# A change to a kernel

A Trainium2 kernel in raw Bass. Each change is traced through the code before it is run; then its result is given, and at the end why.

## The inputs

From the reference program:

~~~python
kernel_name = 'mk_adj_resnorm_d4_adj_r2_55eff1'
~~~

The reference program's inputs, by name, type and shape:

~~~text
x: float32 [128, 128, 256]
adj: float32 [128, 128, 128]
L0_gnn_W1: float32 [512, 256]
L0_gnn_b1: float32 [512]
L0_gnn_gamma: float32 [512]
L0_gnn_beta: float32 [512]
L0_gnn_W2: float32 [256, 512]
L0_gnn_b2: float32 [256]
L1_gnn_W: float32 [256, 512]
L2_gnn_W1: float32 [256, 256]
L2_gnn_b1: float32 [256]
L2_gnn_W2: float32 [256, 256]
L2_gnn_b2: float32 [256]
L2_gnn_W3: float32 [256, 256]
L2_gnn_b3: float32 [256]
L3_gnn_kernel: float32 [256, 256]
~~~

## The kernel

This version passes the check below. Parts that the changes do not touch are left out, as marked.

~~~python
from contextlib import ExitStack
import concourse.bass as bass
from concourse import mybir
F32 = mybir.dt.float32
F32R = mybir.dt.float32r
ALU = mybir.AluOpType
ACT = mybir.ActivationFunctionType
AX_X = mybir.AxisListType.X
LN_EPS = 1e-5
DEG_EPS = 1e-6
TINY = 1.1754944e-38
LAG = dict(prep=-1, G=0, Tr=0, Gx=0,
           R=1, P=1, GP=1,
           x1=2, xT=2, XAB=2, AXB=2,
           x2=3, Ax2=3, H1=3, H1W=3, H2=3,
           H2W=4, AP3=4, Ax3=4, TK=4,
           F=5)
BANK = dict(R=0, Ax2=0, Tr=0, GP=0, H1=1, Gx=1, XAB=2, AXB=2, TK=2, H2=3, xT=4, P=4,
            H2W=6, H1W=6, G=7, AP3=7, Ax3=7)
BANKS = 8
FILL = 3
def build(nc, x, adjT, w1T, w2T, wab, v1, v2, v3, wk, columns, rows, eye, out):
    NP, C, GP_, D = x.shape
    DH = w1T.shape[2]
    KD, KH = D // C, DH // C
    assert (C, GP_, D, DH) == (128, 2, 256, 512) and NP % 2 == 0 and NP > 8
    END = NP + LAG["F"]
    with ExitStack() as ctx:
        def sb(name, shape, dt=F32):
            return ctx.enter_context(nc.sbuf_tensor(name, [C, *shape], dt))
        def hi_lo(name, shape):
            return [sb(f"{name}_hi", shape, F32R), sb(f"{name}_lo", shape, F32R)]
        def sem(name):
            return ctx.enter_context(nc.semaphore(name))
        psum = ctx.enter_context(nc.psum_tensor("psum", [C, BANKS, 512], F32))
# ... lines 36 to 46 left out
        RING = 4
        x_in = sb("x_in", [RING, 2, D])
        at_in = sb("at_in", [RING, 2, C])
        HT = sb("HT", [2, C])
        ht_count, be, be_inv = sb("ht_count", [2]), sb("be", [2]), sb("be_inv", [2])
        BH = sb("BH", [2, C + 1])
        dn_max, dn_inv, dinv = sb("dn_max", [2]), sb("dn_inv", [2]), sb("dinv", [2])
        Gd = sb("Gd", [2, C])
        GT = [sb(f"GT{b}", [2, C]) for b in range(2)]
        gx = hi_lo("gx", [KD, 2, C])
        r_f, r_s = sb("r_f", [KH, 2, C]), hi_lo("r", [KH, 2, C])
        sq, sq2, sq1 = sb("sq", [KH, 2, C]), sb("sq2", [2, 2, C]), sb("sq1", [2, C])
        h_mean2, h_var = sb("h_mean2", [2]), sb("h_var", [2])
        h_veps, h_std, h_rstd = sb("h_veps", [2]), sb("h_std", [2]), sb("h_rstd", [2])
        p_f = sb("p_f", [2, D])
        xb = sb("xb", [2, D])
        A = [hi_lo(f"A{b}", [2, C]) for b in range(RING)]
        A_f = [sb(f"A{b}_f", [2, C]) for b in range(RING)]
        degm, rdeg = sb("degm", [2]), sb("rdeg", [2])
        x1 = sb("x1", [2, D])
        x1T = hi_lo("x1T", [KD, 2, C])
# ... lines 68 to 81 left out
            def __init__(self, name):
                self.s = sb(f"{name}_s", [2, D])
                self.st, self.mv = sb(f"{name}_st", [2, 6]), sb(f"{name}_mv", [2, 2])
                self.std, self.rstd = sb(f"{name}_std", [2]), sb(f"{name}_rstd", [2])
                self.shift, self.shifted = sb(f"{name}_shift", [2]), sem(f"{name}_shifted")
                self.summed, self.stats = sem(f"{name}_summed"), sem(f"{name}_stats")
                self.varied, self.rooted = sem(f"{name}_varied"), sem(f"{name}_rooted")
                self.inverted, self.done = sem(f"{name}_inverted"), sem(f"{name}_done")
        n1, n2, n3, n4 = Norm("n1"), Norm("n2"), Norm("n3"), Norm("n4")
# ... lines 91 to 102 left out
        pe_did = {s: sem(f"pe_{s}") for s in BANK}
# ... lines 104 to 107 left out
        w_made, gt_made, gx_hi, gx_lo = (sem(s) for s in ("w_made", "gt_made", "gx_hi", "gx_lo"))
        r_relu, r_hi = [sem(f"r_relu{j}") for j in range(2)], [sem(f"r_hi{j}") for j in range(2)]
        r_lo = [sem(f"r_lo{j}") for j in range(2)]
        sq_made, sq_half, sq_sum = sem("sq_made"), sem("sq_half"), sem("sq_sum")
        hm2, hv, hve, hstd, hrstd = (sem(s) for s in ("h_mean2", "h_var", "h_veps", "h_std", "h_rstd"))
        deg_max, deg_inv = sem("deg_max"), sem("deg_inv")
        p_made, xb_made = sem("p_made"), sem("xb_made")
        a_hi, a_lo, a_copied = sem("a_hi"), sem("a_lo"), sem("a_copied")
        x1T_hi, x1T_lo = sem("x1T_hi"), sem("x1T_lo")
        xa_out, xbw_hi, xbw_lo = sem("xa_out"), sem("xbw_hi"), sem("xbw_lo")
        agg_made = sem("agg_made")
        x2c_made = sem("x2c_made")
        ax2_hi, ax2_lo = sem("ax2_hi"), sem("ax2_lo")
# ... lines 121 to 125 left out
        def begun(pair):
            return pair >= 0
        def upto(pair):
            return min(pair, NP - 1) + 1
        def first(n, j):
            return n == j
        def active(stage, n):
            return 0 <= n - LAG[stage] < NP
        def bank(stage, pair):
            if stage == "Tr" and pair in (1, 2):
                return 3
            if stage == "GP" and pair == 0:
                return 2
            if stage == "xT" and pair == 0:
                return 6
            return BANK[stage]
        def steps(fill, body):
            fill()
            for n in range(FILL, END):
                body(n, n)
        def at_count(p, k):
            return 16 * (p // RING + 1)
        def f(ap):
            return ap.bitcast(F32)
        def bc(ap, shape, axis):
            return ap.unsqueeze(axis).to_broadcast(shape)
        block = ctx.enter_context(nc.Block())
        @block.sync
        def _(sp):
            def load(pair):
                sp.dma_start(at_in[:, pair % RING], adjT[pair]).then_inc(at_loaded[pair % RING], 16)
                sp.dma_start(x_in[:, pair % RING], x[pair]).then_inc(x_loaded[pair % RING], 16)
            def input_free(p):
                sp.wait_ge(pe_did["Gx"], upto(p))
                sp.wait_ge(xb_made, upto(p))
                sp.wait_ge(pe_did["G"], upto(p))
                sp.wait_ge(w_made, upto(p))
                sp.wait_ge(a_copied, upto(p))
                sp.wait_ge(a_lo, upto(p))
            def fill():
                sp.dma_start(at_in[:, 0], adjT[0]).then_inc(at_loaded[0], 16)
                sp.dma_start(ident[:], eye).then_inc(eye_loaded, 16)
                sp.dma_start(columns_s[:], columns).then_inc(columns_loaded, 16)
                sp.dma_start(x_in[:, 0], x[0]).then_inc(x_loaded[0], 16)
                for h in range(2):
                    sp.dma_start(w2T_f[h], w2T[:, 2 * h:2 * h + 2]).then_inc(w2_loaded, 16)
                for h in range(2):
                    half = slice(h * 2 * C, (h + 1) * 2 * C)
                    sp.dma_start(w1T_f[:, :, half], w1T[:, :, half]).then_inc(w1_loaded[h], 16)
                load(1)
                sp.dma_start(rows_b[:], rows.partition_broadcast(C)).then_inc(rows_loaded, 16)
                for kk in range(KD):
                    sp.dma_start(wab_f[kk], wab[:, kk]).then_inc(wab_loaded, 16)
                load(2)
                for dst, src in ((v_f[0], v1), (v_f[1], v2), (v_f[2], v3), (wk_f, wk)):
                    sp.dma_start(dst, src).then_inc(v_loaded, 16)
                load(3)
                input_free(0)
                load(4)
            def body(n, k):
                if n + 2 < NP:
                    input_free(n - 2)
                    load(n + 2)
                if active("F", n):
                    p = n - LAG["F"]
                    sp.wait_ge(n4.done, upto(p))
                    sp.dma_start(out[p], x4[p % 2][:]).then_inc(stored[p % 2], 16)
# ... lines 193 to 196 left out
        def _(pe):
            ALL = slice(None)
            def mm(o, a, b, start, stop):
                return pe.matmul(o, a, b, start=start, stop=stop)
            def product(o, terms, start=True, stop=True):
                for t, (a, b) in enumerate(terms):
                    mm(o, a[0], b[0], start and t == 0, False)
                    mm(o, a[0], b[1], False, False)
                    last = mm(o, a[1], b[0], False, stop and t == len(terms) - 1)
                return last
            def part(s, *idx):
                return [s[0][idx], s[1][idx]]
            def cols(m):
                return slice(m * C, (m + 1) * C)
            def propagate_T(stage, state, adj):
                for m in range(KD):
                    for g in range(2):
                        last = mm(psum[:, BANK[stage], (2 * m + g) * C:(2 * m + g + 1) * C],
                                  state[:, g, cols(m)], adj[:, g, :], True, True)
                last.then_inc(pe_did[stage], 1)
            def weigh(stage, stateT, w):
                for g in range(2):
                    last = product(psum[:, BANK[stage], g * D:(g + 1) * D],
                                   [(part(stateT, ALL, m, g), part(w, ALL, m)) for m in range(KD)])
                last.then_inc(pe_did[stage], 1)
            def G(n, k):
                p = n
                pe.wait_ge(bh_made, upto(p))
                pe.wait_ge(w_made, upto(p))
                if begun(p - 5):
                    pe.wait_ge(ax3_lo, upto(p - 5))
                for g in range(2):
                    last = mm(psum[:, BANK["G"], g * (C + 1):(g + 1) * (C + 1)], HT[:, g, :], BH[:, g, :],
                              True, True)
                last.then_inc(pe_did["G"], 1)
            def Tr(n, k):
                p = n
                if first(n, 0):
# ... lines 235 to 240 left out
                for g in range(2):
                    last = pe.transpose(psum[:, bank("Tr", p), cols(g)], Gd[:, g, :], ident[:])
                last.then_inc(pe_did["Tr"], 1)
            def Gx(n, k):
                p = n
                pe.wait_ge(gt_made, upto(p))
                pe.wait_ge(x_loaded[k % RING], at_count(p, k))
                if first(n, 1) or first(n, 2):
                    pe.wait_ge(r_relu[0], upto(p - 1))
                if begun(n - 3):
                    pe.wait_ge(h1_relu, upto(n - 3))
                propagate_T("Gx", x_in[:, k % RING], GT[k % 2])
# ... lines 253 to 267 left out
            def P(n, k):
# ... lines 269 to 271 left out
                if begun(n - 2):
                    if not first(n, 2):
                        pe.wait_ge(x1T_lo, upto(n - 2))
                    pe.wait_ge(p_made, upto(n - 2))
                for h in range(2):
                    pe.wait_ge(r_lo[h], upto(p))
# ... lines 278 to 281 left out
                pe.wait_ge(sq_sum, upto(p))
                for g in range(2):
                    last = mm(psum[:, BANK["P"] + g, D + 2:D + 3], sq1[:, g, :], ones[:, 0:1], True, True)
                last.then_inc(pe_did["P"], 1)
            def GP(n, k):
                p = n - 1
                pe.wait_ge(p_made, upto(p))
                if not first(n, 1):
                    pe.wait_ge(gt_made, upto(n))
                for g in range(2):
                    last = mm(psum[:, bank("GP", p), g * D:(g + 1) * D], GT[(k - 1) % 2][:, g, :],
                              p_f[:, g, :], True, True)
                last.then_inc(pe_did["GP"], 1)
            def xT(n, k):
                p = n - 2
                pe.wait_ge(n1.done, upto(p))
                if not first(n, 2):
                    pe.wait_ge(p_made, upto(p))
                for m in range(KD):
                    for g in range(2):
                        last = pe.transpose(psum[:, bank("xT", p), (2 * m + g) * C:(2 * m + g + 1) * C],
                                            x1[:, g, cols(m)], ident[:])
                last.then_inc(pe_did["xT"], 1)
            def XAB(n, k):
# ... lines 306 to 309 left out
                    pe.wait_ge(h2_relu, upto(n - 4))
                if begun(n - 5):
                    pe.wait_ge(tk_relu, upto(n - 5))
                if first(n, 2):
                    pe.wait_ge(wab_lo, KD)
                    pe.wait_ge(n1.summed, upto(p))
                    pe.wait_ge(gt_made, upto(n))
                for g in range(2):
                    last = product(psum[:, BANK["XAB"] + g, :],
                                   [(part(x1T, ALL, m, g), part(wab_s, ALL, m)) for m in range(KD)])
                last.then_inc(pe_did["XAB"], 1)
            def AXB(n, k):
                p = n - 2
                pe.wait_ge(xbw_hi, upto(p))
                pe.wait_ge(xbw_lo, upto(p))
                pe.wait_ge(a_hi, upto(p))
                pe.wait_ge(a_lo, upto(p))
                for g in range(2):
                    last = product(psum[:, BANK["AXB"] + g, 0:D + 2],
                                   [(part(A[(k - 2) % RING], ALL, g), part(xbw, ALL, g))])
                last.then_inc(pe_did["AXB"], 1)
            def Ax2(n, k):
                p = n - 3
                pe.wait_ge(n2.done, upto(p))
                pe.wait_ge(a_copied, upto(p))
                pe.wait_ge(r_relu[1], upto(n - 1))
                propagate_T("Ax2", x2, A_f[(k - 3) % RING])
            def H1(n, k):
                p = n - 3
                pe.wait_ge(ax2_hi, upto(p))
                pe.wait_ge(ax2_lo, upto(p))
                pe.wait_ge(r_relu[0], upto(n - 1))
                if first(n, 3):
                    pe.wait_ge(v_lo, 4)
                for m in range(KD):
                    last = product(psum[:, BANK["H1"], m * 2 * C:(m + 1) * 2 * C],
                                   [(part(v_s[0], ALL, kk, cols(m)), part(ax2, ALL, kk)) for kk in range(KD)])
                last.then_inc(pe_did["H1"], 1)
            def H1W(n, k):
                p = n - 3
                pe.wait_ge(h1_hi, upto(p))
                pe.wait_ge(h1_lo, upto(p))
                if begun(n - 4):
                    pe.wait_ge(h2w_lo, upto(n - 4))
                weigh("H1W", h1_s, v_s[1])
            def H2(n, k):
                p = n - 3
                pe.wait_ge(h1w_out, upto(p))
                if begun(n - 2):
                    pe.wait_ge(agg_made, upto(n - 2))
                propagate_T("H2", h1w, A_f[(k - 3) % RING])
            def H2W(n, k):
                p = n - 4
                pe.wait_ge(h2_hi, upto(p))
                pe.wait_ge(h2_lo, upto(p))
                pe.wait_ge(h1w_out, upto(p))
                weigh("H2W", h2_s, v_s[2])
            def AP3(n, k):
                p = n - 4
                pe.wait_ge(h2w_hi, upto(p))
                pe.wait_ge(h2w_lo, upto(p))
                pe.wait_ge(gd_made, upto(n))
                for g in range(2):
                    last = product(psum[:, BANK["AP3"], g * D:(g + 1) * D],
                                   [(part(A[(k - 4) % RING], ALL, g), part(h2w, ALL, g))])
                last.then_inc(pe_did["AP3"], 1)
            def Ax3(n, k):
                p = n - 4
                pe.wait_ge(n3.done, upto(p))
                propagate_T("Ax3", x3, A_f[(k - 4) % RING])
            def TK(n, k):
                p = n - 4
                pe.wait_ge(ax3_hi, upto(p))
                pe.wait_ge(ax3_lo, upto(p))
                pe.wait_ge(agg_made, upto(n - 2))
                weigh("TK", ax3, wk_s)
            def w2_columns():
                pe.wait_ge(w2_scaled, KH)
                for m in range(KH):
                    last = mm(psum[:, 2, 0:D], ones[:], w2g[:, m, :], m == 0, m == KH - 1)
                last.then_inc(w2_sums, 1)
            def betaW_rows():
                pe.wait_ge(beta_made, KH)
                for m in range(KH):
                    last = mm(psum[:, 3, 0:D], beta_b[:, m, :], w2T_f[m // 2][:, m % 2], m == 0, m == KH - 1)
                last.then_inc(betaW_sums, 1)
            def fill():
                G(0, 0)
                Tr(0, 0)
                Gx(0, 0)
                w2_columns()
                R(1, 1)
                G(1, 1)
                Tr(1, 1)
                Gx(1, 1)
                P(1, 1)
                betaW_rows()
                R(2, 2)
                GP(1, 1)
                G(2, 2)
                P(2, 2)
                xT(2, 2)
                Tr(2, 2)
                Gx(2, 2)
                XAB(2, 2)
                GP(2, 2)
                AXB(2, 2)
            def body(n, k):
# ... lines 418 to 439 left out
                if active("H1W", n):
                    H1W(n, k)
                if active("Ax3", n):
                    Ax3(n, k)
                if active("Gx", n):
                    Gx(n, k)
                if active("GP", n):
                    GP(n, k)
                if active("H2", n):
                    H2(n, k)
                if active("TK", n):
                    TK(n, k)
            steps(fill, body)
        @block.scalar
        def _(act):
            def copy(o, i):
                return act.activation(o, i, ACT.Copy)
            def split_hi(stage, dst, signal, p, used):
                act.wait_ge(pe_did[stage], upto(p))
                if begun(p - 1):
                    act.wait_ge(used, upto(p - 1))
                copy(dst[0][:].rearrange("p a b -> p (a b)") if len(dst[0].shape) == 3 else
                     dst[0][:].rearrange("p a b c -> p (a b c)"),
                     psum[:, bank(stage, p), 0:2 * D]).then_inc(signal, 1)
            def root(nm, p):
                act.wait_ge(nm.varied, upto(p))
                if begun(p - 1):
                    act.wait_ge(nm.inverted, upto(p - 1))
                act.activation(nm.std[:], nm.mv[:, :, 1], ACT.Sqrt, bias=eps_c[:, 0:1]).then_inc(nm.rooted, 1)
            def apply(nm, p, dst):
                act.wait_ge(nm.shifted, upto(p))
                for g in range(2):
                    last = act.activation(dst[:, g, :], nm.s[:, g, :], ACT.Identity,
                                          scale=nm.rstd[:, g:g + 1], bias=nm.shift[:, g:g + 1])
                last.then_inc(nm.done, 1)
            def relu_out(stage, m, dst, bias, extra=0):
                return act.activation(dst[:, m].rearrange("p g c -> p (g c)"),
                                      psum[:, BANK[stage] + extra, (m % 2) * 2 * C:(m % 2 + 1) * 2 * C],
                                      ACT.Relu, bias=bias[:, m:m + 1])
            def relu_r(n, k, h):
                p = n - 1
                if h == 0:
                    act.wait_ge(pe_R0, upto(p))
                    if first(n, 1):
                        act.wait_ge(w1_lo, 2)
                    if begun(p - 1):
                        act.wait_ge(sq_made, upto(p - 1))
                        act.wait_ge(r_lo[1], upto(p - 1))
                else:
                    act.wait_ge(pe_did["R"], upto(p))
                for m in (2 * h, 2 * h + 1):
                    last = relu_out("R", m, r_f, b1_c, 1 - h)
                last.then_inc(r_relu[h], 1)
            def round_r(n, k, h):
                p = n - 1
                act.wait_ge(r_relu[h], upto(p))
                if begun(p - 1):
                    act.wait_ge(pe_did["P"], upto(p - 1))
                copy(r_s[0][:, 2 * h:2 * h + 2], r_f[:, 2 * h:2 * h + 2]).then_inc(r_hi[h], 1)
            def square_r(n, k):
                p = n - 1
                act.wait_ge(r_relu[1], upto(p))
                if begun(p - 1):
                    act.wait_ge(sq_half, upto(p - 1))
                act.activation(sq[:], r_f[:], ACT.Square).then_inc(sq_made, 1)
            def copy_A(n, k):
                p = n - 1
                act.wait_ge(at_loaded[(k - 1) % RING], at_count(p, k - 1))
                if begun(n - 5):
                    act.wait_ge(pe_did["Ax3"], upto(n - 5))
                copy(A[(k - 1) % RING][0][:], at_in[:, (k - 1) % RING]).then_inc(a_hi, 1)
                copy(A_f[(k - 1) % RING][:], at_in[:, (k - 1) % RING]).then_inc(a_copied, 1)
            def copy_GT(n, k):
                p = n
                act.wait_ge(pe_did["Tr"], upto(p))
                if begun(p - 2):
                    act.wait_ge(pe_did["GP"], upto(p - 2))
                copy(GT[k % 2][:].rearrange("p a b -> p (a b)"),
                     psum[:, bank("Tr", p), 0:2 * C]).then_inc(gt_made, 1)
            def split_gx(n, k):
                split_hi("Gx", gx, gx_hi, n, pe_did["R"])
            def split_x1T(n, k):
                split_hi("xT", x1T, x1T_hi, n - 2, pe_did["XAB"])
            def square_mean(n, k):
                b = BANK["P"]
                act.wait_ge(pe_did["P"], upto(n - 1))
                act.activation(h_mean2[:], psum[:, b:b + 2, D], ACT.Square, scale=1.0 / DH).then_inc(hm2, 1)
            def root_h(n, k):
                act.wait_ge(hve, upto(n - 1))
                act.activation(h_std[:], h_veps[:], ACT.Sqrt).then_inc(hstd, 1)
            def out_XAB(n, k):
                p = n - 2
                act.wait_ge(pe_did["XAB"], upto(p))
                if begun(p - 1):
                    act.wait_ge(pe_did["AXB"], upto(p - 1))
                b = BANK["XAB"]
                copy(xbw[0][:, :, 0:D], psum[:, b:b + 2, D:2 * D]).then_inc(xbw_hi, 1)
                if begun(p - 1):
                    act.wait_ge(agg_made, upto(p - 1))
                copy(xa[:], psum[:, b:b + 2, 0:D]).then_inc(xa_out, 1)
            def weight_column(n, k):
                q = n + 1
                act.wait_ge(at_loaded[(k + 1) % RING], at_count(q, k + 1))
                if begun(n):
                    act.wait_ge(pe_did["G"], upto(n))
                copy(BH[:, :, C:C + 1], at_in[:, (k + 1) % RING, :, 0:1]).then_inc(w_made, 1)
            def split_w1(h):
                half = slice(h * 2 * C, (h + 1) * 2 * C)
                act.wait_ge(w1_loaded[h], 16)
                copy(w1T_s[0][:, :, half], w1T_f[:, :, half]).then_inc(w1_hi, 1)
            def fill():
                act.wait_ge(consts_step, 1)
                act.activation(h_std[:, 0:1], eps_c[:], ACT.Sqrt).then_inc(table_loaded, 1)
                act.wait_ge(table_loaded, 1)
                weight_column(-1, -1)
                act.wait_ge(columns_loaded, 16)
                copy_GT(0, 0)
                split_w1(0)
                split_gx(0, 0)
                split_w1(1)
                weight_column(0, 0)
                relu_r(1, 1, 0)
                round_r(1, 1, 0)
                relu_r(1, 1, 1)
                round_r(1, 1, 1)
                square_r(1, 1)
                copy_GT(1, 1)
                split_gx(1, 1)
                weight_column(1, 1)
                copy_A(1, 1)
                act.wait_ge(wab_loaded, 16 * KD)
                for kk in range(KD):
                    copy(wab_s[0][:, kk], wab_f[kk]).then_inc(wab_hi, 1)
                square_mean(1, 1)
                root_h(1, 1)
                relu_r(2, 2, 0)
                round_r(2, 2, 0)
                relu_r(2, 2, 1)
                round_r(2, 2, 1)
                root(n1, 0)
                square_r(2, 2)
                copy_A(2, 2)
                split_x1T(2, 2)
                square_mean(2, 2)
                copy_GT(2, 2)
                root_h(2, 2)
                split_gx(2, 2)
                weight_column(2, 2)
                act.wait_ge(v_loaded, 16 * 4)
                for dst, src in ((v_s[0], v_f[0]), (v_s[1], v_f[1])):
                    copy(dst[0][:], src).then_inc(v_hi, 1)
                out_XAB(2, 2)
                for dst, src in ((v_s[2], v_f[2]), (wk_s, wk_f)):
                    copy(dst[0][:], src).then_inc(v_hi, 1)
                root(n1, 1)
                root(n2, 0)
            def body(n, k):
# ... lines 597 to 624 left out
                if active("H1", n):
# ... lines 626 to 632 left out
                    if begun(p - 1):
                        act.wait_ge(pe_did["H1W"], upto(p - 1))
                    copy(h1_s[0][:], h1_f[:]).then_inc(h1_hi, 1)
                if active("AP3", n):
                    p = n - 4
                    root(n3, p)
                    if begun(p - 1):
                        act.wait_ge(pe_did["Ax3"], upto(p - 1))
                        act.wait_ge(n4.summed, upto(p - 1))
                        act.wait_ge(x3_nz, upto(p - 1))
                    apply(n3, p, x3)
                if active("F", n):
                    root(n4, n - 5)
                if active("P", n):
                    square_mean(n, k)
                if active("Tr", n):
                    copy_GT(n, k)
                if active("P", n):
                    root_h(n, k)
                if active("H1W", n):
                    p = n - 3
                    act.wait_ge(pe_did["H1W"], upto(p))
                    if begun(p - 1):
                        act.wait_ge(pe_did["H2"], upto(p - 1))
                    copy(h1w[:].rearrange("p g d -> p (g d)"),
                         psum[:, BANK["H1W"], 0:2 * D]).then_inc(h1w_out, 1)
                if active("Ax3", n):
                    split_hi("Ax3", ax3, ax3_hi, n - 4, pe_did["TK"])
                if active("Gx", n):
                    split_gx(n, k)
                if active("F", n):
                    p = n - 5
                    if p >= 2:
                        act.wait_ge(stored[p % 2], 16 * (p // 2))
                    apply(n4, p, x4[(k - 5) % 2])
                if active("H2", n):
                    p = n - 3
                    act.wait_ge(pe_did["H2"], upto(p))
                    if begun(p - 1):
                        act.wait_ge(h2_lo, upto(p - 1))
                    relu_out("H2", 0, h2_f, c2_c)
                    relu_out("H2", 1, h2_f, c2_c).then_inc(h2_relu, 1)
                    act.wait_ge(h2_relu, upto(p))
                    if begun(p - 1):
                        act.wait_ge(pe_did["H2W"], upto(p - 1))
                    copy(h2_s[0][:], h2_f[:]).then_inc(h2_hi, 1)
                if active("AXB", n):
                    root(n2, n - 2)
# ... lines 681 to 691 left out
        def _(dve):
            def split_lo(dst, src, signal):
                return dve.tensor_tensor(dst[1][:], src, f(dst[0][:]), ALU.subtract).then_inc(signal, 1)
            def flat(b):
                return psum[:, b, 0:2 * D]
            def stats(nm, p):
                dve.wait_ge(nm.summed, upto(p))
                for g in range(2):
                    last = dve.bn_stats(nm.st[:, g, :], nm.s[:, g, :])
                last.then_inc(nm.stats, 1)
            def mean_var(nm):
                for g in range(2):
                    last = dve.bn_aggr(nm.mv[:, g, :], nm.st[:, g, :])
                last.then_inc(nm.varied, 1)
            def stats_alone(nm, p):
                stats(nm, p)
                dve.wait_ge(nm.stats, upto(p))
                dve.memset(wait_pad[:], 0.0)
                mean_var(nm)
            def invert(nm, p):
                dve.wait_ge(nm.rooted, upto(p))
                if begun(p - 1):
                    dve.wait_ge(nm.done, upto(p - 1))
                dve.reciprocal(nm.rstd[:], nm.std[:]).then_inc(nm.inverted, 1)
            def shift(nm, p):
                dve.wait_ge(nm.inverted, upto(p))
                dve.scalar_tensor_tensor(out=nm.shift[:], in0=nm.mv[:, :, 0], scalar=-1.0, in1=nm.rstd[:],
                                         op0=ALU.mult, op1=ALU.mult).then_inc(nm.shifted, 1)
            def make_x1(n, k):
                p = n - 2
                invert(n1, p)
                if begun(p - 1):
                    dve.wait_ge(pe_did["xT"], upto(p - 1))
                dve.wait_ge(n1.inverted, upto(p))
                for g in range(2):
                    last = dve.tensor_scalar(x1[:, g, :], n1.s[:, g, :], n1.mv[:, g, 0:1], n1.rstd[:, g:g + 1],
                                             ALU.subtract, ALU.mult)
                last.then_inc(n1.done, 1)
            def split_x1T(n, k):
                dve.wait_ge(x1T_hi, upto(n - 2))
                split_lo(x1T, flat(bank("xT", n - 2)), x1T_lo)
            def split_gx(n, k):
                dve.wait_ge(gx_hi, upto(n))
                split_lo(gx, flat(BANK["Gx"]), gx_lo)
            def split_xbw(n, k):
                p = n - 2
                dve.wait_ge(xbw_hi, upto(p))
                dve.wait_ge(xa_out, upto(p))
                dve.tensor_tensor(xbw[1][:, :, 0:D], psum[:, BANK["XAB"]:BANK["XAB"] + 2, D:2 * D],
                                  f(xbw[0][:, :, 0:D]), ALU.subtract).then_inc(xbw_lo, 1)
            g_dn = psum[:, BANK["G"], 0:2 * (C + 1)].rearrange("p (g c) -> p g c", g=2)
            dn = g_dn[:, :, C]
            def degree_max(n, k):
                dve.wait_ge(pe_did["G"], upto(n))
                dve.tensor_scalar(dn_max[:], dn, TINY, None, ALU.max).then_inc(dn_1, 1)
            def degree_recip(n, k):
                dve.wait_ge(dn_1, upto(n))
                dve.reciprocal(dn_inv[:], dn_max[:]).then_inc(dn_2, 1)
            def degree_inverse(n, k):
                dve.wait_ge(dn_2, upto(n))
                dve.scalar_tensor_tensor(out=dinv[:], in0=dn, scalar=0.0, in1=dn_inv[:],
                                         op0=ALU.is_gt, op1=ALU.mult).then_inc(dn_3, 1)
            def make_Gd(n, k):
                dve.wait_ge(dn_3, upto(n))
                if begun(n - 1):
                    dve.wait_ge(pe_did["Tr"], upto(n - 1))
                dve.tensor_tensor(Gd[:], g_dn[:, :, 0:C], bc(dinv[:], [C, 2, C], 2), ALU.mult).then_inc(gd_made, 1)
            def edges(n, k):
                q = n + 1
                dve.wait_ge(at_loaded[(k + 1) % RING], at_count(q, k + 1))
                if begun(n):
                    dve.wait_ge(pe_did["G"], upto(n))
                dve.tensor_scalar(HT[:], at_in[:, (k + 1) % RING], 0.0, None, ALU.not_equal).then_inc(ht_made, 1)
            def edge_count(n, k):
                dve.wait_ge(ht_made, upto(n + 1))
                dve.tensor_reduce(ht_count[:], HT[:], AX_X, ALU.add).then_inc(ht_counted, 1)
            def edge_max(n, k):
                q = n + 1
                dve.wait_ge(ht_counted, upto(q))
                dve.tensor_scalar(be[:], ht_count[:], 1.0, None, ALU.max).then_inc(be_max, 1)
            def edge_inverse(n, k):
                q = n + 1
                dve.wait_ge(be_max, upto(q))
                if begun(q - 1):
                    dve.wait_ge(bh_made, upto(q - 1))
                dve.reciprocal(be_inv[:], be[:]).then_inc(be_made, 1)
            def prep(n, k):
                edges(n, k)
                edge_count(n, k)
                edge_max(n, k)
                edge_inverse(n, k)
            def scale_G(n, k):
                degree_max(n, k)
                degree_recip(n, k)
                degree_inverse(n, k)
                make_Gd(n, k)
            def wide_var(n, k):
                b = BANK["P"]
                dve.wait_ge(hm2, upto(n - 1))
                dve.scalar_tensor_tensor(out=h_var[:], in0=psum[:, b:b + 2, D + 2], scalar=1.0 / DH,
                                         in1=h_mean2[:], op0=ALU.mult, op1=ALU.subtract).then_inc(hv, 1)
                dve.wait_ge(hv, upto(n - 1))
                dve.scalar_tensor_tensor(out=h_veps[:], in0=h_var[:], scalar=LN_EPS,
                                         in1=eps_c[:].to_broadcast([C, 2]),
                                         op0=ALU.add, op1=ALU.max).then_inc(hve, 1)
            def wide_invert(n, k):
                dve.wait_ge(hstd, upto(n - 1))
                dve.reciprocal(h_rstd[:], h_std[:]).then_inc(hrstd, 1)
            def make_p(n, k):
                p, b = n - 1, BANK["P"]
                if first(n, 1):
                    dve.wait_ge(betaW_made, 1)
                dve.wait_ge(hrstd, upto(p))
                if begun(p - 1):
                    dve.wait_ge(pe_did["GP"], upto(p - 1))
                for g in range(2):
                    last = dve.scalar_tensor_tensor(out=p_f[:, g, :], in0=psum[:, b + g, 0:D],
                                                    scalar=h_rstd[:, g:g + 1], in1=betaW[:],
                                                    op0=ALU.mult, op1=ALU.add)
                last.then_inc(p_made, 1)
            def node_degree_max(n, k):
                dve.wait_ge(pe_did["AXB"], upto(n - 2))
                dve.tensor_scalar(degm[:], psum[:, BANK["AXB"]:BANK["AXB"] + 2, D], DEG_EPS, None,
                                  ALU.max).then_inc(deg_max, 1)
            def node_degree_recip(n, k):
                dve.wait_ge(deg_max, upto(n - 2))
                dve.reciprocal(rdeg[:], degm[:]).then_inc(deg_inv, 1)
            def make_agg(n, k):
                p = n - 2
                dve.wait_ge(xa_out, upto(p))
                dve.wait_ge(deg_inv, upto(p))
                for g in range(2):
                    last = dve.scalar_tensor_tensor(out=agg[:, g, :], in0=psum[:, BANK["AXB"] + g, 0:D],
                                                    scalar=rdeg[:, g:g + 1],
                                                    in1=xa[:, g, :], op0=ALU.mult, op1=ALU.add)
                last.then_inc(agg_made, 1)
            def sum_n2(n, k):
                p = n - 2
                dve.wait_ge(agg_made, upto(p))
                if begun(p - 1):
                    dve.wait_ge(n2.done, upto(p - 1))
                dve.scalar_tensor_tensor(out=n2.s[:], in0=agg[:], scalar=0.0, in1=x1[:],
                                         op0=ALU.max, op1=ALU.add).then_inc(n2.summed, 1)
            def sum_n1(n, k):
                p = n - 1
                dve.wait_ge(pe_did["GP"], upto(p))
                dve.wait_ge(xb_made, upto(p))
                dve.scalar_tensor_tensor(out=n1.s[:].rearrange("p g d -> p (g d)"),
                                         in0=xb[:].rearrange("p g d -> p (g d)"), scalar=2.0,
                                         in1=flat(bank("GP", p)), op0=ALU.mult,
                                         op1=ALU.add).then_inc(n1.summed, 1)
            def split_w1(h):
                half = slice(h * 2 * C, (h + 1) * 2 * C)
                dve.wait_ge(w1_hi, h + 1)
                dve.tensor_tensor(w1T_s[1][:, :, half], w1T_f[:, :, half], f(w1T_s[0][:, :, half]),
                                  ALU.subtract).then_inc(w1_lo, 1)
# ... lines 848 to 918 left out
            def body(n, k):
                if active("x1", n):
                    make_x1(n, k)
                if active("F", n):
                    p = n - 5
                    dve.wait_ge(n3.done, upto(p))
                    if begun(p - 1):
                        dve.wait_ge(n4.summed, upto(p - 1))
                    for g in range(2):
                        last = dve.tensor_scalar(nz[:, g, :], x3[:, g, :], 0.0, 0.0, ALU.not_equal, ALU.add,
# ... lines 929 to 956 left out
                if active("AP3", n):
                    p = n - 4
                    dve.wait_ge(pe_did["AP3"], upto(p))
                    dve.wait_ge(x2c_made, upto(p))
                    if begun(p - 1):
                        dve.wait_ge(n3.done, upto(p - 1))
                    dve.tensor_tensor(n3.s[:].rearrange("p g d -> p (g d)"), flat(BANK["AP3"]),
                                      x2c[(k - 4) % 2][:].rearrange("p g d -> p (g d)"),
                                      ALU.add).then_inc(n3.summed, 1)
# ... lines 966 to 979 left out
                if active("F", n):
                    dve.wait_ge(n4.stats, upto(n - 5))
                    dve.memset(wait_pad[:], 0.0)
                    mean_var(n4)
                if active("AP3", n):
                    shift(n3, n - 4)
                if active("P", n):
                    wide_var(n, k)
                if active("AXB", n):
                    node_degree_max(n, k)
                if active("F", n):
                    invert(n4, n - 5)
                if active("P", n):
                    wide_invert(n, k)
                if active("AXB", n):
                    node_degree_recip(n, k)
                if active("F", n):
                    shift(n4, n - 5)
                if active("P", n):
                    make_p(n, k)
                if active("AXB", n):
                    make_agg(n, k)
                if active("Ax3", n):
                    dve.wait_ge(ax3_hi, upto(n - 4))
                    split_lo(ax3, flat(BANK["Ax3"]), ax3_lo)
                if active("AXB", n):
                    sum_n2(n, k)
                if active("Gx", n):
                    split_gx(n, k)
                if active("GP", n):
                    sum_n1(n, k)
                if active("AXB", n):
                    stats_alone(n2, n - 2)
                if active("GP", n):
                    stats(n1, n - 1)
# ... lines 1015 to 1027 left out
        def _(pool):
            def lo(dst, src, signal):
                return pool.tensor_tensor(dst[1][:], src, f(dst[0][:]), ALU.subtract).then_inc(signal, 1)
            def low_r(n, k, h):
                p = n - 1
                pool.wait_ge(r_hi[h], upto(p))
                if begun(p - 1):
                    pool.wait_ge(pe_did["P"], upto(p - 1))
                half = slice(2 * h, 2 * h + 2)
                pool.tensor_tensor(r_s[1][:, half], r_f[:, half], f(r_s[0][:, half]),
                                   ALU.subtract).then_inc(r_lo[h], 1)
            def add_squares(n, k):
                p = n - 1
                pool.wait_ge(sq_made, upto(p))
                pool.tensor_tensor(sq2[:], sq[:, 0:2], sq[:, 2:4], ALU.add).then_inc(sq_half, 1)
                pool.wait_ge(sq_half, upto(p))
                pool.tensor_tensor(sq1[:], sq2[:, 0], sq2[:, 1], ALU.add).then_inc(sq_sum, 1)
            def low_A(n, k):
                pool.wait_ge(a_hi, upto(n - 1))
                lo(A[(k - 1) % RING], at_in[:, (k - 1) % RING], a_lo)
            def make_BH(n, k):
                q = n + 1
                pool.wait_ge(be_made, upto(q))
                if begun(n):
                    pool.wait_ge(pe_did["G"], upto(n))
                pool.tensor_tensor(BH[:, :, 0:C], HT[:], bc(be_inv[:], [C, 2, C], 2), ALU.mult).then_inc(bh_made, 1)
            def make_xb(n, k):
                p = n - 1
                if first(n, 1):
                    pool.wait_ge(consts_made, 1)
                if begun(p - 1):
                    pool.wait_ge(n1.summed, upto(p - 1))
                pool.tensor_tensor(xb[:], x_in[:, (k - 1) % RING], bc(b2half[:], [C, 2, D], 1),
                                   ALU.add).then_inc(xb_made, 1)
            def fill():
                make_BH(-1, -1)
                make_BH(0, 0)
                low_r(1, 1, 0)
                low_r(1, 1, 1)
                add_squares(1, 1)
                low_A(1, 1)
                make_BH(1, 1)
                make_xb(1, 1)
                low_r(2, 2, 0)
                low_r(2, 2, 1)
                add_squares(2, 2)
                low_A(2, 2)
                make_xb(2, 2)
                make_BH(2, 2)
                pool.wait_ge(v_hi, 4)
                for dst, src in ((v_s[0], v_f[0]), (v_s[1], v_f[1]), (v_s[2], v_f[2]), (wk_s, wk_f)):
                    lo(dst, src, v_lo)
            def body(n, k):
                if active("F", n):
                    p = n - 5
                    pool.wait_ge(tk_relu, upto(p))
                    pool.wait_ge(mask_made, upto(p))
                    if begun(p - 1):
                        pool.wait_ge(n4.done, upto(p - 1))
                    pool.tensor_tensor(n4.s[:], tk[:], bc(mask[:], [C, 2, D], 2), ALU.mult).then_inc(tk_masked, 1)
                if active("R", n):
                    low_r(n, k, 0)
# ... lines 1090 to 1092 left out
                if active("F", n):
                    pool.wait_ge(tk_masked, upto(n - 5))
                    pool.tensor_tensor(n4.s[:], n4.s[:], x3[:], ALU.add).then_inc(n4.summed, 1)
                if active("H1", n):
                    pool.wait_ge(h1_hi, upto(n - 3))
                    lo(h1_s, h1_f[:], h1_lo)
                if active("prep", n):
                    make_BH(n, k)
                if active("x2", n):
                    p = n - 3
                    pool.wait_ge(n2.done, upto(p))
                    if begun(p - 2):
                        pool.wait_ge(n3.summed, upto(p - 2))
                    pool.tensor_tensor(x2c[(k - 3) % 2][:], x2[:], bc(c3_b, [C, 2, D], 1),
                                       ALU.add).then_inc(x2c_made, 1)
                if active("GP", n):
                    make_xb(n, k)
                if active("H2", n):
                    pool.wait_ge(h2_hi, upto(n - 3))
                    lo(h2_s, h2_f[:], h2_lo)
            steps(fill, body)
def kernel(x, adj, L0_gnn_W1, L0_gnn_b1, L0_gnn_gamma, L0_gnn_beta, L0_gnn_W2, L0_gnn_b2, L1_gnn_W,
           L2_gnn_W1, L2_gnn_b1, L2_gnn_W2, L2_gnn_b2, L2_gnn_W3, L2_gnn_b3, L3_gnn_kernel):
    import numpy as np
# ... lines 1117 to 1119 left out
    N, C, D = x.shape
    def chunks(w):
        w = np.asarray(w)
        return np.ascontiguousarray(w.reshape(w.shape[0] // C, C, w.shape[1]).transpose(1, 0, 2))
    def column(v):
        return np.ascontiguousarray(np.asarray(v).reshape(-1, C).T)
# ... lines 1126 to 1139 left out
    args = [nc.dram_tensor(name, a.shape, mybir.dt.from_np(a.dtype), kind="ExternalInput").ap()
            for name, a in arrays.items()]
    out = nc.dram_tensor("out", (N // 2, C, 2, D), F32, kind="ExternalOutput").ap()
# ... lines 1143 to 1147 left out
~~~

## The check

Each version is built for the chip and then run in the instruction-level simulator with its race detector on. The run must end, and the outputs must be finite and agree with the reference within bounds. A version can fail by a data race, a semaphore race, a deadlock, NaN or inf, wrong values, a read of memory that it has not written, or a refusal by the build. The simulator fills memory that was never written with NaN and refuses most reads of bytes that still belong to an earlier tile.

## Change 1, to the kernel above

~~~diff
--- before.py
+++ after.py
@@ -53,12 +53,13 @@
         dn_max, dn_inv, dinv = sb("dn_max", [2]), sb("dn_inv", [2]), sb("dinv", [2])
         Gd = sb("Gd", [2, C])
         GT = [sb(f"GT{b}", [2, C]) for b in range(2)]
+        GT_s = [hi_lo(f"GT{b}", [2, C]) for b in range(2)]
         gx = hi_lo("gx", [KD, 2, C])
         r_f, r_s = sb("r_f", [KH, 2, C]), hi_lo("r", [KH, 2, C])
         sq, sq2, sq1 = sb("sq", [KH, 2, C]), sb("sq2", [2, 2, C]), sb("sq1", [2, C])
         h_mean2, h_var = sb("h_mean2", [2]), sb("h_var", [2])
         h_veps, h_std, h_rstd = sb("h_veps", [2]), sb("h_std", [2]), sb("h_rstd", [2])
-        p_f = sb("p_f", [2, D])
+        p_f, p_s = sb("p_f", [2, D]), hi_lo("p", [2, D])
         xb = sb("xb", [2, D])
         A = [hi_lo(f"A{b}", [2, C]) for b in range(RING)]
         A_f = [sb(f"A{b}_f", [2, C]) for b in range(RING)]
@@ -111,7 +112,8 @@
         sq_made, sq_half, sq_sum = sem("sq_made"), sem("sq_half"), sem("sq_sum")
         hm2, hv, hve, hstd, hrstd = (sem(s) for s in ("h_mean2", "h_var", "h_veps", "h_std", "h_rstd"))
         deg_max, deg_inv = sem("deg_max"), sem("deg_inv")
-        p_made, xb_made = sem("p_made"), sem("xb_made")
+        p_made, p_hi, p_lo, xb_made = sem("p_made"), sem("p_hi"), sem("p_lo"), sem("xb_made")
+        gt_hi, gt_lo = sem("gt_hi"), sem("gt_lo")
         a_hi, a_lo, a_copied = sem("a_hi"), sem("a_lo"), sem("a_copied")
         x1T_hi, x1T_lo = sem("x1T_hi"), sem("x1T_lo")
         xa_out, xbw_hi, xbw_lo = sem("xa_out"), sem("xbw_hi"), sem("xbw_lo")
@@ -285,12 +287,14 @@
                 last.then_inc(pe_did["P"], 1)
             def GP(n, k):
                 p = n - 1
-                pe.wait_ge(p_made, upto(p))
+                pe.wait_ge(p_hi, upto(p))
+                pe.wait_ge(p_lo, upto(p))
+                pe.wait_ge(gt_lo, upto(p))
                 if not first(n, 1):
-                    pe.wait_ge(gt_made, upto(n))
-                for g in range(2):
-                    last = mm(psum[:, bank("GP", p), g * D:(g + 1) * D], GT[(k - 1) % 2][:, g, :],
-                              p_f[:, g, :], True, True)
+                    pe.wait_ge(gt_hi, upto(n))
+                for g in range(2):
+                    last = product(psum[:, bank("GP", p), g * D:(g + 1) * D],
+                                   [(part(GT_s[(k - 1) % 2], ALL, g), part(p_s, ALL, g))])
                 last.then_inc(pe_did["GP"], 1)
             def xT(n, k):
                 p = n - 2
@@ -313,7 +317,7 @@
                 if first(n, 2):
                     pe.wait_ge(wab_lo, KD)
                     pe.wait_ge(n1.summed, upto(p))
-                    pe.wait_ge(gt_made, upto(n))
+                    pe.wait_ge(gt_hi, upto(n))
                 for g in range(2):
                     last = product(psum[:, BANK["XAB"] + g, :],
                                    [(part(x1T, ALL, m, g), part(wab_s, ALL, m)) for m in range(KD)])
@@ -390,6 +394,7 @@
                 last.then_inc(w2_sums, 1)
             def betaW_rows():
                 pe.wait_ge(beta_made, KH)
+                pe.wait_ge(gt_hi, 2)
                 for m in range(KH):
                     last = mm(psum[:, 3, 0:D], beta_b[:, m, :], w2T_f[m // 2][:, m % 2], m == 0, m == KH - 1)
                 last.then_inc(betaW_sums, 1)
@@ -443,10 +448,10 @@
                     Ax3(n, k)
                 if active("Gx", n):
                     Gx(n, k)
+                if active("H2", n):
+                    H2(n, k)
                 if active("GP", n):
                     GP(n, k)
-                if active("H2", n):
-                    H2(n, k)
                 if active("TK", n):
                     TK(n, k)
             steps(fill, body)
@@ -516,6 +521,15 @@
                     act.wait_ge(pe_did["GP"], upto(p - 2))
                 copy(GT[k % 2][:].rearrange("p a b -> p (a b)"),
                      psum[:, bank("Tr", p), 0:2 * C]).then_inc(gt_made, 1)
+                if p < NP:
+                    copy(GT_s[k % 2][0][:].rearrange("p a b -> p (a b)"),
+                         psum[:, bank("Tr", p), 0:2 * C]).then_inc(gt_hi, 1)
+            def round_p(n, k):
+                p = n - 1
+                act.wait_ge(p_made, upto(p))
+                if begun(p - 1):
+                    act.wait_ge(pe_did["GP"], upto(p - 1))
+                copy(p_s[0][:], p_f[:]).then_inc(p_hi, 1)
             def split_gx(n, k):
                 split_hi("Gx", gx, gx_hi, n, pe_did["R"])
             def split_x1T(n, k):
@@ -572,6 +586,7 @@
                     copy(wab_s[0][:, kk], wab_f[kk]).then_inc(wab_hi, 1)
                 square_mean(1, 1)
                 root_h(1, 1)
+                round_p(1, 1)
                 relu_r(2, 2, 0)
                 round_r(2, 2, 0)
                 relu_r(2, 2, 1)
@@ -583,6 +598,7 @@
                 square_mean(2, 2)
                 copy_GT(2, 2)
                 root_h(2, 2)
+                round_p(2, 2)
                 split_gx(2, 2)
                 weight_column(2, 2)
                 act.wait_ge(v_loaded, 16 * 4)
@@ -636,19 +652,21 @@
                 if active("AP3", n):
                     p = n - 4
                     root(n3, p)
+                if active("P", n):
+                    square_mean(n, k)
+                if active("AP3", n):
+                    p = n - 4
                     if begun(p - 1):
                         act.wait_ge(pe_did["Ax3"], upto(p - 1))
                         act.wait_ge(n4.summed, upto(p - 1))
                         act.wait_ge(x3_nz, upto(p - 1))
                     apply(n3, p, x3)
+                if active("P", n):
+                    root_h(n, k)
+                if active("Tr", n):
+                    copy_GT(n, k)
                 if active("F", n):
                     root(n4, n - 5)
-                if active("P", n):
-                    square_mean(n, k)
-                if active("Tr", n):
-                    copy_GT(n, k)
-                if active("P", n):
-                    root_h(n, k)
                 if active("H1W", n):
                     p = n - 3
                     act.wait_ge(pe_did["H1W"], upto(p))
@@ -656,6 +674,8 @@
                         act.wait_ge(pe_did["H2"], upto(p - 1))
                     copy(h1w[:].rearrange("p g d -> p (g d)"),
                          psum[:, BANK["H1W"], 0:2 * D]).then_inc(h1w_out, 1)
+                if active("GP", n):
+                    round_p(n, k)
                 if active("Ax3", n):
                     split_hi("Ax3", ax3, ax3_hi, n - 4, pe_did["TK"])
                 if active("Gx", n):
@@ -803,7 +823,8 @@
                     dve.wait_ge(betaW_made, 1)
                 dve.wait_ge(hrstd, upto(p))
                 if begun(p - 1):
-                    dve.wait_ge(pe_did["GP"], upto(p - 1))
+                    dve.wait_ge(p_hi, upto(p - 1))
+                    dve.wait_ge(p_lo, upto(p - 1))
                 for g in range(2):
                     last = dve.scalar_tensor_tensor(out=p_f[:, g, :], in0=psum[:, b + g, 0:D],
                                                     scalar=h_rstd[:, g:g + 1], in1=betaW[:],
@@ -987,25 +1008,23 @@
                     wide_var(n, k)
                 if active("AXB", n):
                     node_degree_max(n, k)
-                if active("F", n):
-                    invert(n4, n - 5)
+                if active("AXB", n):
+                    node_degree_recip(n, k)
                 if active("P", n):
                     wide_invert(n, k)
-                if active("AXB", n):
-                    node_degree_recip(n, k)
-                if active("F", n):
-                    shift(n4, n - 5)
-                if active("P", n):
                     make_p(n, k)
                 if active("AXB", n):
                     make_agg(n, k)
+                if active("F", n):
+                    invert(n4, n - 5)
+                    shift(n4, n - 5)
                 if active("Ax3", n):
                     dve.wait_ge(ax3_hi, upto(n - 4))
                     split_lo(ax3, flat(BANK["Ax3"]), ax3_lo)
+                if active("Gx", n):
+                    split_gx(n, k)
                 if active("AXB", n):
                     sum_n2(n, k)
-                if active("Gx", n):
-                    split_gx(n, k)
                 if active("GP", n):
                     sum_n1(n, k)
                 if active("AXB", n):
@@ -1051,6 +1070,18 @@
                 if begun(n):
                     pool.wait_ge(pe_did["G"], upto(n))
                 pool.tensor_tensor(BH[:, :, 0:C], HT[:], bc(be_inv[:], [C, 2, C], 2), ALU.mult).then_inc(bh_made, 1)
+            def low_p(n, k):
+                p = n - 1
+                pool.wait_ge(p_hi, upto(p))
+                if begun(p - 1):
+                    pool.wait_ge(pe_did["GP"], upto(p - 1))
+                lo(p_s, p_f[:], p_lo)
+            def low_GT(n, k):
+                pool.wait_ge(gt_made, upto(n))
+                pool.wait_ge(gt_hi, upto(n))
+                if begun(n - 2):
+                    pool.wait_ge(pe_did["GP"], upto(n - 2))
+                lo(GT_s[k % 2], GT[k % 2][:], gt_lo)
             def make_xb(n, k):
                 p = n - 1
                 if first(n, 1):
@@ -1062,18 +1093,23 @@
             def fill():
                 make_BH(-1, -1)
                 make_BH(0, 0)
+                low_GT(0, 0)
                 low_r(1, 1, 0)
                 low_r(1, 1, 1)
                 add_squares(1, 1)
                 low_A(1, 1)
                 make_BH(1, 1)
                 make_xb(1, 1)
+                low_p(1, 1)
+                low_GT(1, 1)
                 low_r(2, 2, 0)
                 low_r(2, 2, 1)
                 add_squares(2, 2)
                 low_A(2, 2)
                 make_xb(2, 2)
+                low_p(2, 2)
                 make_BH(2, 2)
+                low_GT(2, 2)
                 pool.wait_ge(v_hi, 4)
                 for dst, src in ((v_s[0], v_f[0]), (v_s[1], v_f[1]), (v_s[2], v_f[2]), (wk_s, wk_f)):
                     lo(dst, src, v_lo)
@@ -1101,12 +1137,17 @@
                 if active("x2", n):
                     p = n - 3
                     pool.wait_ge(n2.done, upto(p))
+                    if active("P", n):
+                        pool.wait_ge(hve, upto(n - 1))
                     if begun(p - 2):
                         pool.wait_ge(n3.summed, upto(p - 2))
                     pool.tensor_tensor(x2c[(k - 3) % 2][:], x2[:], bc(c3_b, [C, 2, D], 1),
                                        ALU.add).then_inc(x2c_made, 1)
                 if active("GP", n):
                     make_xb(n, k)
+                    low_p(n, k)
+                if active("Tr", n):
+                    low_GT(n, k)
                 if active("H2", n):
                     pool.wait_ge(h2_hi, upto(n - 3))
                     lo(h2_s, h2_f[:], h2_lo)
~~~

### Trace

1. Hunks in order.
   - Allocation adds `GT_s` (four F32R tiles of 1 KiB per partition) and `p_s` (two of 2 KiB), 8 KiB in all.
   - Four semaphores are new: `p_hi`, `p_lo`, `gt_hi`, `gt_lo`.
   - `GP` reads the split pairs through `product`.
   - `XAB` (first) and `betaW_rows` wait on `gt_hi`.
   - PE body: `H2` now precedes `GP`.
   - `copy_GT` gains a second read of the Tr bank; `round_p` is new. Both fill and body call it.
   - ACT body: `square_mean`, `root_h` and `copy_GT` are reordered around `apply(n3)` and `root(n4)`.
   - `make_p` waits on `p_hi` and `p_lo` in place of `pe_did["GP"]`.
   - DVE body: the degree ops are adjacent, n4's invert and shift come later, and `split_gx` comes before `sum_n2`.
   - Pool: `low_p`, `low_GT`, and an `hve` wait before `x2c`.

2. Names and legality. `hi_lo("p")` makes SBUF names `p_hi` and `p_lo`, equal to semaphore names. Does that clash? `hi_lo("gx")` with `sem("gx_hi")` is the same pairing in code that builds, so the two kinds do not collide. `GT0_hi` differs from `GT0`. Pool's new ops read and write SBUF only (`GT`, `GT_s`, `p_f`, `p_s`), while the PSUM reads are on ACT. That agrees with the Trainium skill's PSUM page, which bars GpSimd from PSUM. Shapes are [128,2,128] and [128,2,256] on both sides. Growth is 8 KiB and the full total cannot be formed from the printed lines.

3. `GP` arithmetic. `product` issues hi·hi with start, hi·lo, then lo·hi with stop. Output is 256 fp32 per g, or 1024 bytes, so both halves lie in one 2 KiB bank. Does g=1's start damage g=0? It clears bits, not data, and g=0's three matmuls are already issued and need no further accumulation. Only lo·lo is dropped, as in the other products.

4. `GT` and `GT_s` reuse. Pair 0 uses slot 0, pair 1 slot 1, pair 2 slot 0 again. `copy_GT(2)` waits `pe_did["GP"] >= 1`. `GP(1)` for pair 0 waited `gt_lo >= 1`, so pool's reads of `GT[0]` and `GT_s[0][0]` are over. `Gx(0)` read `GT[0]` earlier on PE, whose matmuls complete in program order. `low_GT(2)` also waits `GP >= 1` before writing the lo tile. At n=7 slot 1 is guarded by `GP >= 6`, pair 5's product, the last user. At n=NP there is no copy, and `GP` needs `gt_lo >= NP`, reached at iteration NP-1.

5. `p_f` and `p_s` reuse. `make_p` for pair 1 waits `p_hi >= 1` and `p_lo >= 1`; these are exactly the two readers of `p_f`. `round_p` for pair 1 overwrites `p_s[0]` after `GP >= 1`, which itself followed `p_lo >= 1`, so pool's read of the hi tile is also covered. `low_p` has the same GP guard on `p_s[1]`. Removing the GP wait from `make_p` leaves no PE reader behind, since PE no longer reads `p_f`.

6. The extra PSUM read. `gt_made` now fires before ACT's second copy, so each later writer of that bank is a question.
   - Pair 0, bank 0: `R(1)` writes banks 0 and 1. Its waits are left out. It consumes `gx`, whose hi half ACT copies after both GT copies, on a queue the PSUM page calls strict FIFO.
   - Pair 1, bank 3: `betaW_rows` now waits `gt_hi >= 2`.
   - Pair 2, bank 3: `XAB(2)` writes banks 2 and 3, and waits `gt_hi >= 3`.
   - Pair n≥3, bank 0: `GP(n)` waits `gt_hi >= n+1`. The moved `H2` uses bank 3 and needs no bank 0 clearance. `Gx` in bank 1 may run beside the copy harmlessly.

7. `H2` before `GP`. `H2` waits `h1w_out` for pair n-3 and `agg_made` for n-2. Bank 3's last readers are `make_agg` and the degree op, both covered by `agg_made`. DVE reaches `make_agg` without waiting for the current GP: `make_p` needs only the previous pair's `p_hi` and `p_lo`. So no cycle forms here.

8. ACT and DVE body order. ACT: `root(n3)`, `square_mean`, `apply(n3)`, `root_h`, `copy_GT`, `root(n4)`, h1w copy, `round_p`, ax3, gx.
   - `square_mean` waits P(n). PE's P is in left-out lines before `H1W`; `Ax3`, which needs `n3.done`, comes after `H1W`.
   - `apply(n3)` needs `shift(n3)`, which DVE issues before `wide_var`, with no wait on `apply`.
   - `root_h` needs `hve`, from `wide_var`. `wide_invert` then needs `hstd`, and AXB, whose PE issue precedes `H1W`.
   - `round_p` needs `p_made`; DVE issues `make_p` before waiting for `ax3_hi` or `gx_hi`. Had `split_gx` stood before `make_p`, this would lock; it does not.
   - `invert(n4)` waits `n4.rooted`, which ACT gives before `round_p`; `shift(n4)` precedes ACT's `apply(n4)`.

9. Same-engine reads after writes on DVE. Could the adjacent `node_degree_max` and `node_degree_recip` read stale data, the hazard the VectorE page reports? `dve.wait_ge(deg_max, ...)` stands between them. `shift(n4)` directly behind `invert(n4)` has the `inverted` wait. `split_gx` and `sum_n2` share no operands, and `sum_n2` has its own `agg_made` wait.

10. Pool body at n=5. The `x2` block waits `hve >= 5`. Its producer depends on P(5), hence on `low_r(5)` and the squares, whose calls are partly in left-out lines. `R` and `P` have the same lag, and `low_r` is printed ahead of `x2`. DVE's earlier AP3 step needs `x2c_made` for pair 1, made at n=4. `low_p` then waits the current `p_hi` and the previous GP. `low_GT` waits `gt_hi >= 6`. Neither depends on pool's later h2 work.

11. Fill. PE issues P(1), `betaW_rows`, R(2), GP(1). `betaW_rows` needs `copy_GT(1)`, issued on ACT before `round_p(1,1)`. `round_p(1,1)` needs `make_p(1)`, hence betaW, with no return to `relu_r(2)`. Pool's `low_p(1,1)` precedes `low_r(2)`; its producer is that same ACT call.
    At n=2, ACT's `round_p(2,2)` precedes `split_gx(2,2)`. A DVE fill with `split_gx(2,2)` ahead of `make_p(2,2)` would lock, but DVE's fill is left out, so this stays open. The printed body uses the safe order. Pool's `low_p(2,2)` before `make_BH(2,2)` holds back only the G of pair 3, which no fill step needs.

12. Weighing. No fault appears in the printed lines. The riskiest new access is ACT's second read of the Tr bank, closed by the `gt_hi` waits in `GP`, `XAB` and `betaW_rows`. The remaining risk is a deadlock through the unseen DVE fill order. The forecast is that the version passes.

Verdict before the run: it passes the check (chance of passing: 88 in 100).

### Result

The version passed the check.

## Why change 1 passed

A near version failed with a data race:

~~~text
PsumBankConflict: PSUM bank conflict (core 0): PE WRITE(psum) and the earlier Activation READ(psum) both use PSUM bank 3, partitions 0-31, and nothing orders them: the earlier instruction is Activation instruction #40 and engine PE is only synchronized with Activation instructions through #39.
Prior Instruction I-13757 : ACT Activation out=[dt.float32r@GT0_hi_set:[[256, 128], [1, 256]]] in=[dt.float32@psum_set+1536:[[4096, 128], [1, 256]], 0, 1, 0] func=ActivationFunctionType.Copy  update:S[gt_hi]++1
[cut]
~~~

From that version to this one:

~~~diff
--- before.py
+++ after.py
@@ -318,5 +318,5 @@
                     pe.wait_ge(wab_lo, KD)
                     pe.wait_ge(n1.summed, upto(p))
-                    pe.wait_ge(gt_made, upto(n))
+                    pe.wait_ge(gt_hi, upto(n))
                 for g in range(2):
                     last = product(psum[:, BANK["XAB"] + g, :],
@@ -395,4 +395,5 @@
             def betaW_rows():
                 pe.wait_ge(beta_made, KH)
+                pe.wait_ge(gt_hi, 2)
                 for m in range(KH):
                     last = mm(psum[:, 3, 0:D], beta_b[:, m, :], w2T_f[m // 2][:, m % 2], m == 0, m == KH - 1)
~~~

`copy_GT` now reads the Tr bank twice: the old copy increments `gt_made`, and a second copy into `GT_s[k % 2][0]` increments `gt_hi`. A PE write ordered only by `gt_made` can therefore meet the second read. `bank` puts Tr for pairs 1 and 2 in bank 3, and in the fill the first PE writer of that bank after each is `betaW_rows` and `XAB(2, 2)`. `betaW_rows` writes `psum[:, 3, 0:D]` and now has `pe.wait_ge(gt_hi, 2)`, which covers pair 1. `XAB(2, 2)` writes banks 2 and 3 and now has `pe.wait_ge(gt_hi, upto(n))`, a value of 3, which covers pair 2.

The near version lacked the first line and had `gt_made` in the second. Its message names PE against Activation instruction #40, a Copy from `psum_set+1536` (element 1536 is the start of bank 3) into `GT0_hi_set` with `S[gt_hi]++1`; PE was synchronized only through #39. Output `GT0` in bank 3 means pair 2. The printed part of the message does not give the PE instruction, but the first PE write to bank 3 after `Tr(2, 2)` in the fill is `XAB(2, 2)`, which waited for that pair's `gt_made` and not its `gt_hi`. The near version also lacked the `betaW_rows` wait, but the printed part of the message reports no race on pair 1 and `GT1`.

The deciding rule, bank and partitions shared by two engines with nothing ordering them, comes from the message; the PSUM page of the Trainium skill gives the chip's counterpart.

The trace in hindsight. The forecast was right. Step 6 decided it: it listed the writers of bank 3 after each Tr copy and closed them with `gt_hi >= 2` and `gt_hi >= 3`, the two lines that differ from the near version.

Step 6 rested on left-out lines for the waits of `R(1)`. Step 8 rested on them for where P and AXB are issued in the PE body. Step 10 did so for the square calls, and step 11 left the DVE fill order open. The pass settles that this order does not deadlock in the simulator, that the SBUF total fits, and that the build accepts equal tile and semaphore names.

To carry over. When a second read of a PSUM bank is added behind an existing signal, list every later access to that bank on another engine, reads as well as writes, fill-only bank assignments included, and check that each waits, directly or through another engine, on the last read's semaphore or on that of a later compute instruction or drain of the reading engine, as `R(1)` does through `gx`.
